# A change to a kernel

A Trainium2 kernel in Tile. Each change is traced through the code before it is run; then its result is given, and at the end why.

## The inputs

The reference program's inputs, by name, type and shape:

~~~text
x: float32 [64, 256, 256]
adj: int32 [64, 256, 256]
L0_gnn_W: float32 [256, 256]
L0_gnn_a: float32 [512, 1]
L0_ffn_W_in: float32 [256, 1160]
L0_ffn_conv_w: float32 [640, 4]
L0_ffn_conv_b: float32 [640]
L0_ffn_dt_bias: float32 [8]
L0_ffn_A_log: float32 [8]
L0_ffn_D: float32 [8]
L0_ffn_norm_w: float32 [512]
L0_ffn_W_out: float32 [512, 256]
L0_ffn_W_lin: float32 [256, 256]
L0_ffn_b_lin: float32 [256]
L1_gnn_adj: float32 [1]
L1_gnn_weight: float32 [4, 256, 256]
L1_gnn_bias: float32 [256]
L1_ffn_gate_w: float32 [256, 8]
L1_ffn_gate_b: float32 [8]
L1_ffn_w1: float32 [8, 256, 1024]
L1_ffn_b1: float32 [8, 1024]
L1_ffn_w2: float32 [8, 1024, 256]
L1_ffn_b2: float32 [8, 256]
~~~

## The kernel

This version passes the check below. Parts that the changes do not touch are left out, as marked.

~~~python
import math
from contextlib import ExitStack
import concourse.bass as bass
import concourse.tile as tile
from concourse import mybir
from concourse._compat import with_exitstack
from concourse.masks import make_identity
F32 = mybir.dt.float32
F32R = mybir.dt.float32r
BF16 = mybir.dt.bfloat16
I32 = mybir.dt.int32
AF = mybir.ActivationFunctionType
ALU = mybir.AluOpType
AX = mybir.AxisListType
PSUM = bass.MemoryType.PSUM
DRAM = bass.MemoryType.DRAM
P = 128
NEG_BIG = -9.0e15
FAR = float(1 << 20)
EXP_BITS = 0x7F800000
@with_exitstack
def gnn_mamba_rgcn_moe(ctx: ExitStack, tc: tile.TileContext, a: dict, out: bass.AP):
    nc = tc.nc
    x, adj = a["x"], a["adj"]
    B, N, D = x.shape
    assert N == 256 and D == 256 and B % 2 == 0
    T = B * N
    NG = B // 2
    NH = a["L0_ffn_A_log"].shape[0]
    DI = a["L0_ffn_norm_w"].shape[0]
    DPROJ = a["L0_ffn_W_in"].shape[1]
    R = a["L1_gnn_weight"].shape[0]
    E, _, F = a["L1_ffn_w1"].shape
    NCT = DI // P
    NFT = F // P
    CAP = max(1, math.ceil(1.25 * T / E))
    ST = -(-CAP // P)
    CAPP = ST * P
    assert ST % 4 == 0
    NB = ST // 4
    NBLK = E * NB
    EPS = 1e-5
    def row(ap):
        return ap.rearrange("(o d) -> o d", o=1)
    ctx.enter_context(nc.allow_non_contiguous_dma("small parameter vectors"))
    const = ctx.enter_context(tc.tile_pool(name="const", bufs=1))
    dram = ctx.enter_context(tc.tile_pool(name="dram", bufs=1, space=DRAM))
    x3d = dram.tile([T, D], F32, name="x3d")
    slots = dram.tile([E * CAPP, 4], F32, name="slots")
    b1d = dram.tile([E, P, NFT], F32, name="b1d")
    ident = const.tile([P, P], F32, name="ident")
    make_identity(nc, ident)
    tri = const.tile([P, 3, P], F32, name="tri")
# ... lines 54 to 59 left out
    trif = tri.rearrange("p k c -> p (k c)")
    upper, ones_pp = tri[:, 0, :], tri[:, 1, :]
    ones_col = tri[:, 1, 0:1]
    tri_b = const.tile([P, 2, P], BF16, name="tri_b")
    nc.vector.tensor_copy(tri_b, tri[:, 0:2, :])
    ident_b = const.tile([P, P], BF16, name="ident_b")
    nc.vector.tensor_copy(ident_b, ident)
    mhalf = const.tile([P, 4], F32, name="mhalf")
    nc.gpsimd.memset(mhalf, -0.5)
    iota_i = const.tile([P, E], I32, name="iota_i")
    nc.gpsimd.iota(iota_i, pattern=[[1, E]], base=0, channel_multiplier=0)
    iota_e = const.tile([P, E], F32, name="iota_e")
    nc.vector.tensor_copy(iota_e, iota_i)
    tok_i = const.tile([P, T // P], I32, name="tok_i")
    nc.gpsimd.iota(tok_i, pattern=[[P, T // P]], base=0, channel_multiplier=1)
    tok = const.tile([P, T // P], F32, name="tok")
    nc.vector.tensor_copy(tok, tok_i)
    work = const.tile([1, 2, NBLK], I32, name="work")
    count = const.tile([1, 1], I32, name="count")
    pass1 = ctx.enter_context(ExitStack())
    wts = pass1.enter_context(tc.tile_pool(name="wts", bufs=1))
    DG, DQ = D + E, D + E + NH
    DA = DQ + 2
    WX = DA + E + NH
    wx = wts.tile([P, 2, WX], F32, name="wx")
    win = wts.tile([P, 2, DPROJ], F32, name="win")
    nc.scalar.dma_start(out=win, in_=a["L0_ffn_W_in"].rearrange("(k p) o -> p k o", p=P))
    wrel = wts.tile([P, R, 2, DG], F32, name="wrel")
# ... lines 88 to 91 left out
    gb = wts.tile([P, E], F32, name="gb")
    nc.scalar.dma_start(out=gb, in_=row(a["L1_ffn_gate_b"]).broadcast_to([P, E]))
    blin = wts.tile([P, DG], F32, name="blin")
    nc.scalar.dma_start(out=blin[:, 0:D], in_=row(a["L0_ffn_b_lin"]).broadcast_to([P, D]))
    brel = wts.tile([P, DG], F32, name="brel")
    nc.scalar.dma_start(out=brel[:, 0:D], in_=row(a["L1_gnn_bias"]).broadcast_to([P, D]))
    dtb = wts.tile([P, NH], F32, name="dtb")
    nc.scalar.dma_start(out=dtb, in_=row(a["L0_ffn_dt_bias"]).broadcast_to([P, NH]))
    aneg = wts.tile([P, NH], F32, name="aneg")
# ... lines 101 to 103 left out
    dch = wts.tile([P, NCT], F32, name="dch")
# ... lines 105 to 109 left out
    cw = wts.tile([P, NCT + 1, 4], F32, name="cw")
    nc.sync.dma_start(out=cw, in_=a["L0_ffn_conv_w"].rearrange("(c p) k -> p c k", p=P))
    nc.vector.tensor_scalar(cw, cw, 0.5, None, ALU.mult)
    cb = wts.tile([P, NCT + 1], F32, name="cb")
    nc.sync.dma_start(out=cb, in_=a["L0_ffn_conv_b"].rearrange("(c p) -> p c", p=P))
    nc.vector.tensor_scalar(cb, cb, 0.5, None, ALU.mult)
    wf = wts.tile([P, NCT, DG], F32, name="wf")
    with tc.tile_pool(name="prep", bufs=1) as prep, tc.tile_pool(
        name="prep_ps", bufs=2, space=PSUM
    ) as prep_ps:
        def centred(dst, src, n):
            ps = prep_ps.tile([P, 512], F32, tag="ps", name="ps")
            for k in range(2):
                nc.tensor.matmul(
                    ps[:, :n], lhsT=ones_pp, rhs=src[:, k, :], start=(k == 0), stop=(k == 1)
                )
            for k in range(2):
                nc.vector.scalar_tensor_tensor(
                    dst[:, k, :], ps[:, :n], -1.0 / D, src[:, k, :], ALU.mult, ALU.add
                )
        def projected(dst, src, n):
            for k in range(2):
                ps = prep_ps.tile([P, 512], F32, tag="ps", name="ps")
# ... lines 133 to 136 left out
                srcT = prep.tile([P, 2 * P], F32, tag="srcT", name="srcT", bufs=2)
                nc.vector.tensor_copy(srcT, ps[:, : 2 * P])
                ps = prep_ps.tile([P, 512], F32, tag="ps", name="ps")
# ... lines 140 to 145 left out
        w0 = prep.tile([P, 2, D], F32, name="w0")
        nc.sync.dma_start(out=w0, in_=a["L0_gnn_W"].rearrange("(k p) o -> p k o", p=P))
        gq0 = prep.tile([P, 2, E + NH], F32, name="gq0")
# ... lines 149 to 158 left out
        for vec, dst in (("L0_ffn_b_lin", blin), ("L1_gnn_bias", brel)):
            col = prep.tile([P, 2], F32, tag="col", name="col", bufs=2)
            nc.sync.dma_start(out=col, in_=a[vec].rearrange("(k p) -> p k", p=P))
            ps = prep_ps.tile([P, 512], F32, tag="ps", name="ps")
# ... lines 163 to 168 left out
        av = prep.tile([P, 2, D], F32, name="av")
# ... lines 170 to 174 left out
        prod = prep.tile([P, 4, D], F32, name="prod")
# ... lines 176 to 181 left out
        nw = prep.tile([P, NCT], F32, name="nw")
        nc.sync.dma_start(out=nw, in_=a["L0_ffn_norm_w"].rearrange("(c p) -> p c", p=P))
        wo = prep.tile([P, NCT, D], F32, name="wo")
        nc.sync.dma_start(out=wo, in_=a["L0_ffn_W_out"].rearrange("(c p) d -> p c d", p=P))
        wl = prep.tile([P, 2, DG], F32, name="wl")
        nc.sync.dma_start(out=wl[:, :, 0:D], in_=a["L0_ffn_W_lin"].rearrange("(k p) d -> p k d", p=P))
        projected(wl[:, :, D:DG], wl[:, :, 0:D], E)
        woT = prep.tile([P, 2, DI], F32, name="woT")
        for k in range(2):
            ps = prep_ps.tile([P, DI], F32, tag="ps", name="ps")
# ... lines 192 to 196 left out
        for c in range(NCT):
            ps = prep_ps.tile([P, DG], F32, tag="ps", name="ps")
# ... lines 199 to 204 left out
        b1r = prep.tile([E * NFT, P], F32, name="b1r")
        nc.sync.dma_start(out=b1r, in_=a["L1_ffn_b1"].rearrange("e (k p) -> (e k) p", p=P))
        ps = prep_ps.tile([P, E * NFT], F32, tag="ps", name="ps")
        nc.tensor.transpose(ps, b1r, ident[: E * NFT, : E * NFT])
        b1t = prep.tile([P, E, NFT], F32, name="b1t")
        nc.vector.tensor_copy(b1t.rearrange("p e k -> p (e k)"), ps)
        nc.sync.dma_start(out=b1d.rearrange("e p k -> p e k"), in_=b1t)
    def moments(pool, src, n):
        st = pool.tile([P, 4, 6], F32, tag="st", name="st")
        mv = pool.tile([P, 4, 2], F32, tag="mv", name="mv")
        ve = pool.tile([P, 4], F32, tag="ve", name="ve")
        rs = pool.tile([P, 4], F32, tag="rs", name="rs")
        for j in range(n):
            nc.vector.bn_stats(st[:, j, :], src[:, j, :])
        for j in range(n):
            nc.vector.bn_aggr(mv[:, j, :], st[:, j, :])
        nc.vector.tensor_scalar(ve[:, :n], mv[:, :n, 1], EPS, None, ALU.add)
        nc.gpsimd.tensor_tensor(rs[:, :n], ve[:, :n], mhalf[:, :n], ALU.pow)
        return mv, ve, rs
    def layernorm(pool, src, dst, n):
        mv, ve, rs = moments(pool, src, n)
        for j in range(n):
            nc.vector.tensor_scalar(
                dst[:, j, :], src[:, j, :], mv[:, j, 0:1], rs[:, j : j + 1],
                ALU.subtract, ALU.mult,
            )
        return rs
    def transposed(ps_pool, src, dst, n):
        for k in range(2):
            ps = ps_pool.tile([P, 512], F32, tag="ps", name="ps")
            for j in range(n):
                nc.tensor.transpose(
                    ps[:, j * P : (j + 1) * P], src[:, j, k * P : (k + 1) * P], ident
                )
            nc.scalar.copy(dst[:, k, : n * P], ps[:, : n * P])
# ... lines 240 to 243 left out
    xp = pass1.enter_context(tc.tile_pool(name="xp", bufs=3))
    ap1 = pass1.enter_context(tc.tile_pool(name="ap1", bufs=1))
    two = pass1.enter_context(tc.tile_pool(name="two", bufs=2))
    sm = pass1.enter_context(tc.tile_pool(name="sm", bufs=2))
    dr2 = pass1.enter_context(tc.tile_pool(name="dr2", bufs=2, space=DRAM))
    psp = pass1.enter_context(tc.tile_pool(name="psp", bufs=8, space=PSUM))
    def psum():
        return psp.tile([P, 512], F32, tag="ps", name="ps")
    blank = ap1.tile([P, E * CAPP * 4 // P], F32, tag="wh", name="blank")
    nc.gpsimd.memset(blank, FAR)
    nc.scalar.dma_start(out=slots.rearrange("(p j) w -> p (j w)", p=P), in_=blank)
    seen = sm.tile([P, E], BF16, tag="seen", name="seen", bufs=1)
    nc.vector.memset(seen, 0.0)
    route = {"run": seen}
    def front(g, st):
        js = slice(4 * g, 4 * g + 4)
        xe = st["x"] = xp.tile([P, 4, DQ], F32, tag="x", name="x")
        xt = xe[:, :, 0:D]
        nc.sync.dma_start(out=xt, in_=xv[:, js, :])
        adji = ap1.tile([P, 4, N], I32, tag="adji", name="adji")
        nc.sync.dma_start(out=adji, in_=adjv[:, js, :])
        adjf = st["adjf"] = two.tile([P, 4, N], BF16, tag="adjf", name="adjf")
        nc.scalar.copy(adjf, adji)
        hide = ap1.tile([P, 4, N], F32, tag="hide", name="hide")
        nc.gpsimd.tensor_scalar(hide, adjf, 1.0, 0.0, ALU.min, ALU.max)
        nc.gpsimd.tensor_scalar(hide, hide, -1.0, -NEG_BIG, ALU.add, ALU.mult)
        xT = ap1.tile([P, 2, 512], F32, tag="xnT", name="xT")
        transposed(psp, xt, xT, 4)
        mv, ve, rs = moments(sm, xt, 4)
        sd = sm.tile([P, 4], F32, tag="sd", name="sd")
        nc.gpsimd.tensor_mul(sd, ve, rs)
        yield 1.0, 2.5, 0.8
        wh = ap1.tile([P, 4, WX], F32, tag="wh", name="wh")
        for j in range(4):
            ps = psum()
            for k in range(2):
# ... lines 280 to 282 left out
                )
            nc.scalar.activation(wh[:, j, :], ps[:, :WX], AF.Copy, scale=rs[:, j : j + 1])
            yield 1.05, 0, (0, 1.0)[j == 3]
        nc.gpsimd.tensor_mul(
            xe[:, :, D:DQ], wh[:, :, DA:WX], sd.unsqueeze(2).to_broadcast([P, 4, E + NH])
        )
        ps = psum()
# ... lines 290 to 294 left out
        ev = ap1.tile([P, 4, N], F32, tag="ev", name="ev")
# ... lines 296 to 302 left out
        mx = sm.tile([P, 4], F32, tag="mx", name="mx")
        nc.vector.tensor_add(ev, ev, hide)
        nc.vector.tensor_reduce(mx, ev, AX.X, ALU.max, negate=True)
        den = sm.tile([P, 4], F32, tag="den", name="den")
# ... lines 307 to 311 left out
        rden = sm.tile([P, 4], F32, tag="rden", name="rden")
        nc.vector.reciprocal(rden, den)
        yield 0.5, 3.9, 5.0, True
        eT = ap1.tile([P, 2, 2, N], F32, tag="eT", name="eT")
        for bi in range(2):
            ps = psum()
            for k in range(2):
                for h in range(2):
# ... lines 320 to 323 left out
                    )
            nc.scalar.copy(eT[:, bi, :, :].rearrange("p k n -> p (k n)"), ps)
            yield 0.5, 0, (0, 0.7)[bi]
        for j in range(4):
# ... lines 328 to 337 left out
            yield 0.95, 1.1
        xn = ap1.tile([P, 4, D], F32, tag="xn", name="xn")
        rs = layernorm(sm, xt, xn, 4)
        e3 = [P, 4, NH]
        dv = sm.tile(e3, F32, tag="dv", name="dv")
        nc.vector.tensor_mul(dv, xe[:, :, DG:DQ], rs.unsqueeze(2).to_broadcast(e3))
        nc.vector.tensor_add(dv, dv, dtb.unsqueeze(1).to_broadcast(e3))
        yield 0, 2.5, 1.5, True
        xnT = ap1.tile([P, 2, 512], F32, tag="xnT", name="xnT")
        transposed(psp, xn, xnT, 4)
        xg = xe[:, :, 0:DG]
        nc.vector.tensor_add(xg, xg, blin.unsqueeze(1).to_broadcast([P, 4, DG]))
        yield 1.0, 1.25, 0.8
        u = sm.tile([P, 4, NH], F32, tag="u", name="u")
        nc.vector.scalar_tensor_tensor(u, dv, -1.0, dv, ALU.mult, ALU.min)
        nc.scalar.activation(u, u, AF.Exp)
        s1 = sm.tile([P, 4, NH], F32, tag="s1", name="s1")
# ... lines 355 to 357 left out
        s2 = sm.tile([P, 4, NH], F32, tag="s2", name="s2")
        nc.vector.tensor_mul(s2, s1, s1)
        q1 = sm.tile([P, 4, NH], F32, tag="q1", name="q1")
# ... lines 361 to 365 left out
        dt = st["dt"] = sm.tile([P, 4, NH], F32, tag="dt", name="dt")
        nc.vector.scalar_tensor_tensor(dt, q1, 2.0, dv, ALU.mult, ALU.add)
        da = sm.tile([P, 4, NH], F32, tag="da", name="da")
        nc.vector.tensor_mul(da, dt, aneg.unsqueeze(1).to_broadcast([P, 4, NH]))
        yield 0, 3.5
        gate = st["gate"] = two.tile([P, NCT, 512], F32, tag="gate", name="gate")
        for c in range(NCT):
# ... lines 373 to 378 left out
            th = two.tile([P, 512], F32, tag="th", name="th")
# ... lines 380 to 383 left out
            yield 1.75, 0.7
        ps = psum()
        for bi in range(2):
            nc.tensor.matmul(
                ps[:NH, bi * N : (bi + 1) * N], lhsT=da[:, 2 * bi, :], rhs=trif[:, 0:N],
                start=True, stop=False,
            )
            nc.tensor.matmul(
                ps[:NH, bi * N + P : (bi + 1) * N], lhsT=da[:, 2 * bi + 1, :], rhs=upper,
                start=False, stop=True,
            )
        csT = sm.tile([NH, 512], F32, tag="csT", name="csT", bufs=1)
        nc.scalar.copy(csT, ps[:NH, :])
        csd = dr2.tile([NH, 512], F32, tag="csd", name="csd")
        nc.sync.dma_start(out=csd, in_=csT)
        csr = csd.rearrange("(o h) t -> o h t", o=1)
        dec = st["dec"] = []
        for bi in range(2):
            t0, t1 = bi * N, bi * N + P
            dm = two.tile([P, NH, N + P], F32, tag="dm", name="dm")
            nc.sync.dma_start(
                out=dm[:, :, 0:N], in_=csr[:, :, t0 : t0 + N].broadcast_to([P, NH, N])
            )
            nc.sync.dma_start(
                out=dm[:, :, N:], in_=csr[:, :, t1 : t1 + P].broadcast_to([P, NH, P])
            )
            for k in (0, N):
                nc.gpsimd.affine_select(
                    out=dm[:, :, k : k + P], in_=dm[:, :, k : k + P], compare_op=ALU.is_ge,
                    fill=-1.0e30, base=0, pattern=[[0, NH], [1, P]], channel_multiplier=-1,
                )
            dec.append(dm)
        ps = psum()
        for j in range(4):
            nc.tensor.transpose(
                ps[:, j * NH : (j + 1) * NH], csT[:, j * P : (j + 1) * P], ident[:NH, :NH]
            )
        cs = st["cs"] = sm.tile([P, 4, NH], F32, tag="cs", name="cs")
        nc.scalar.mul(cs.rearrange("p j h -> p (j h)"), ps[:, : 4 * NH], -1.0)
        yield 2.5, 0
        xh = st["xh"] = two.tile([P, NCT, 512], F32, tag="xh", name="xh")
        bm = st["bm"] = two.tile([64, 512], F32, tag="bm", name="bm")
        cm = st["cm"] = two.tile([64, 512], F32, tag="cm", name="cm")
        for c in (NCT, *range(NCT)):
# ... lines 428 to 433 left out
            y = two.tile([P, 512], F32, tag="y", name="y")
# ... lines 435 to 445 left out
            th = two.tile([P, 512], F32, tag="th", name="th")
# ... lines 447 to 458 left out
            yield 1.75, 3.0
    def middle(g, st):
        xe, adjf, dt, cs = st["x"], st["adjf"], st["dt"], st["cs"]
        xt, xg = xe[:, :, 0:D], xe[:, :, 0:DG]
        gate, xh, bm, cm, dec = st["gate"], st["xh"], st["bm"], st["cm"], st["dec"]
        for bi in range(2):
# ... lines 465 to 474 left out
            dm = dec[bi]
            for h in range(NH):
                nc.scalar.activation(
                    dm[:, h, 0:N], dm[:, h, 0:N], AF.Exp, bias=cs[:, 2 * bi, h : h + 1]
                )
                nc.scalar.activation(
                    dm[:, h, N:], dm[:, h, N:], AF.Exp, bias=cs[:, 2 * bi + 1, h : h + 1]
                )
            nc.vector.tensor_mul(
                dm, dm, ps[:, : N + P].unsqueeze(1).to_broadcast([P, NH, N + P])
            )
            yield 0.8, 3.4
        yield 0, 0, 1.0, True
        xdt = ap1.tile([P, 4, DI], F32, tag="xdt", name="xdt")
        for j in range(4):
# ... lines 490 to 499 left out
            yield 0.5, 0.7
        yield 0, 0, 0.3, True
        yg, sq = gate, xh
        for c in range(NCT):
            ps = psum()
            for bi in range(2):
                for q in range(2):
                    h = 2 * c + q
                    o = ps[q * 64 : (q + 1) * 64, :]
                    nc.tensor.matmul(
                        o[:, bi * N : (bi + 1) * N],
                        lhsT=xdt[:, 2 * bi, h * 64 : (h + 1) * 64],
                        rhs=dec[bi][:, h, 0:N], start=True, stop=False,
                    )
                    nc.tensor.matmul(
                        o[:, bi * N + P : (bi + 1) * N],
                        lhsT=xdt[:, 2 * bi + 1, h * 64 : (h + 1) * 64],
                        rhs=dec[bi][:, h, N:], start=False, stop=True,
                    )
            yt = two.tile([P, 512], F32, tag="th", name="yt")
            nc.vector.scalar_tensor_tensor(
                yt, xh[:, c, :], dch[:, c : c + 1], ps, ALU.mult, ALU.add
# ... lines 522 to 526 left out
            yield 1.3, 1.45
        nc.gpsimd.tensor_add(sq[:, 3, :], sq[:, 3, :], sq[:, 1, :])
        adjT = []
        for bi in range(2):
            ps = psp.tile([P, 512], BF16, tag="ps", name="ps")
# ... lines 532 to 538 left out
            at = two.tile([P, 512], F32, tag="adjT", name="adjT")
            nc.scalar.copy(at, ps)
            adjT.append(at)
            yield 0.3, 0
        st["adjT"] = adjT
        yield 0, 0, 0.3, True
        def out_product(j):
            ps = psum()
            for c in range(NCT):
                nc.tensor.matmul(
                    ps[:, :DG], lhsT=yg[:, c, j * P : (j + 1) * P], rhs=wf[:, c, :],
                    start=(c == 0), stop=(c == NCT - 1),
                )
            return ps
        outs = []
        for j in range(2):
            outs.append(out_product(j))
            yield 1.8, 0
        ps = psum()
# ... lines 558 to 562 left out
        r2 = sm.tile([P, 4], F32, tag="r2", name="r2")
        nc.vector.tensor_scalar(r2, ps[:, 0:4], 1.0 / DI, 4.0 * EPS, ALU.mult, ALU.add)
        r2r = sm.tile([P, 4], F32, tag="r2r", name="r2r")
        nc.gpsimd.tensor_tensor(r2r, r2, mhalf, ALU.pow)
        yield 1.0, 0.2
        for j in range(4):
# ... lines 569 to 574 left out
            yield (0, 1.8)[j > 1], 1.1
    def end(g, st):
        js = slice(4 * g, 4 * g + 4)
        xe, adjT = st["x"], st["adjT"]
        xt, xg = xe[:, :, 0:D], xe[:, :, 0:DG]
        xn = ap1.tile([P, 4, D], F32, tag="xn2", name="xn2")
        layernorm(sm, xt, xn, 4)
        xhi = ap1.tile([P, 4, D], F32R, tag="xhi", name="xhi")
        nc.scalar.copy(xhi, xn)
        xlo = ap1.tile([P, 4, D], F32R, tag="xlo", name="xlo")
        nc.vector.tensor_sub(xlo, xn, xhi.bitcast(F32))
        nc.vector.tensor_add(xg, xg, brel.unsqueeze(1).to_broadcast([P, 4, DG]))
        yield 0, 4.4, 2.8, True
        for bi in range(2):
            hr = ap1.tile([P, 2, R, N], F32, tag="hr", name="hr")
            for rp in range(R // 2):
                rel = two.tile([P, 2, 2, N], F32R, tag="rel", name="rel")
# ... lines 592 to 596 left out
                for d in range(2):
# ... lines 598 to 607 left out
                    yield 0.95, 0.45, (0, 0.7)[rp == 1 and d == 1]
            for h in range(2):
# ... lines 610 to 618 left out
                yield 3.6, 1.1
        nc.sync.dma_start(out=x3v[:, js, :], in_=xt)
        nc.sync.dma_start(out=outv[:, js, :], in_=xt)
        meta = sm.tile([P, 4, 4], F32, tag="meta", name="meta")
# ... lines 623 to 627 left out
        lg = sm.tile(e3, F32, tag="lg", name="lg")
        nc.vector.tensor_mul(lg, xe[:, :, D:DG], rs.unsqueeze(2).to_broadcast(e3))
        nc.vector.tensor_add(lg, lg, gb.unsqueeze(1).to_broadcast(e3))
        lmx = sm.tile([P, 4], F32, tag="lmx", name="lmx")
        nc.vector.tensor_reduce(lmx, lg, AX.X, ALU.max)
        nc.vector.tensor_sub(lg, lg, lmx.unsqueeze(2).to_broadcast(e3))
        ex = sm.tile(e3, F32, tag="ex", name="ex")
        nc.scalar.activation(ex, lg, AF.Exp)
        prb = sm.tile([P, 4], F32, tag="prb", name="prb")
# ... lines 637 to 641 left out
        ei = sm.tile([P, 4], F32, tag="ei", name="ei")
        nc.vector.tensor_reduce(ei, lg, AX.X, ALU.min)
        oh = sm.tile(e3, BF16, tag="oh", name="oh")
        nc.vector.tensor_tensor(oh, iob, ei.unsqueeze(2).to_broadcast(e3), ALU.is_equal)
        run = sm.tile([P, 5, E], BF16, tag="run", name="run", bufs=3)
# ... lines 647 to 650 left out
        yield 0, 4.5, 3.0, True
        ps = psum()
# ... lines 653 to 660 left out
        cnt = sm.tile(e3, F32, tag="cnt", name="cnt")
        nc.vector.tensor_mul(cnt, ps[:, : 4 * E].rearrange("p (j e) -> p j e", j=4), oh)
        pos = sm.tile([P, 4], F32, tag="pos", name="pos")
        nc.vector.tensor_reduce(pos, cnt, AX.X, ALU.add)
        far = sm.tile([P, 4], F32, tag="far", name="far")
# ... lines 666 to 668 left out
        sl = sm.tile([P, 4], I32, tag="sl", name="sl")
# ... lines 670 to 677 left out
        yield 0.3, 2.0
    def record():
        stages = (front, middle, end)
        states = [{} for _ in range(NG)]
        at = [0] * NG
        gens = [None] * NG
        ready = [0.0] * NG
        done = [0.0] * NG
        pe = dve = 0.0
        def may_enter(g):
            k = at[g]
            if g and at[g - 1] <= k:
                return False
            return k or ((g < 2 or at[g - 2] > 1) and (g < 3 or at[g - 3] > 2))
        first = 0
        while first < NG:
            best = None
            for g in range(first, min(first + 4, NG)):
                if at[g] == 3 or (gens[g] is None and not may_enter(g)):
                    continue
                key = max(pe, ready[g])
                if best is None or key < best[0]:
                    best = (key, g)
            g = best[1]
            if gens[g] is None:
                gens[g] = stages[at[g]](g, states[g])
            step = next(gens[g], None)
            if step is None:
                gens[g] = None
                at[g] += 1
                if at[g] == 3:
                    states[g].clear()
                while first < NG and at[first] == 3:
                    first += 1
                continue
            cost, after, wait, all_of_it = (*step, 0.0, False)[:4] if len(step) < 4 else step
            begin = best[0]
            if cost:
                pe = begin + cost
            if after:
                dve = done[g] = max(dve, begin + cost) + after
            ready[g] = (max(done[g], begin + cost) if all_of_it else begin + cost) + wait
    record()
    ps = psum()
    nc.tensor.matmul(ps[:, :E], lhsT=tri_b[:, 1, :], rhs=route["run"], start=True, stop=True)
    tot = sm.tile([P, E], F32, tag="tot", name="tot", bufs=1)
    nc.vector.tensor_copy(tot, ps[:, :E])
    nb = sm.tile([P, E], F32, tag="nb", name="nb", bufs=1)
# ... lines 726 to 728 left out
    end_ = sm.tile([P, E], F32, tag="end", name="end", bufs=1)
# ... lines 730 to 732 left out
    blk_i = sm.tile([P, NBLK], I32, tag="blk_i", name="blk_i", bufs=1)
    nc.gpsimd.iota(blk_i, pattern=[[1, NBLK]], base=0, channel_multiplier=0)
    blk = sm.tile([P, NBLK], F32, tag="blk", name="blk", bufs=1)
    nc.vector.tensor_copy(blk, blk_i)
    we = sm.tile([P, NBLK], F32, tag="we", name="we", bufs=1)
    nc.vector.tensor_scalar(we, blk, end_[:, 0:1], None, ALU.is_ge)
    gap = sm.tile([P, E], F32, tag="gap", name="gap", bufs=1)
    nc.vector.tensor_scalar(gap, nb, -1.0, float(NB), ALU.mult, ALU.add)
    wb = sm.tile([P, NBLK], F32, tag="wb", name="wb", bufs=1)
    nc.vector.scalar_tensor_tensor(wb, we, gap[:, 0:1], blk, ALU.mult, ALU.add)
    for e in range(1, E - 1):
        past = sm.tile([P, NBLK], F32, tag="past", name="past")
# ... lines 745 to 752 left out
    et = ctx.enter_context(tc.tile_pool(name="et", bufs=2))
    es = ctx.enter_context(tc.tile_pool(name="es", bufs=4))
    eps = ctx.enter_context(tc.tile_pool(name="eps", bufs=8, space=PSUM))
# ... lines 756 to 759 left out
    SP = mybir.EngineType.SP
    why = "the list is made of block and expert numbers, clamped to their ranges"
    def homes(n, shape, name, dtype=F32):
        return [et.tile(shape, dtype, tag=f"{name}{i}", name=name, bufs=1) for i in range(n)]
# ... lines 764 to 766 left out
    h_b1, h_b2 = homes(2, [P, NFT], "b1"), homes(2, [P, D], "b2")
    def listed(i, which, limit):
        return nc.values_load(
            work[0:1, which, i : i + 1], engines=[SP], min_val=0, max_val=limit - 1,
            skip_runtime_bounds_check_because=why,
        )
    def fetch_slots(i):
        if i < NBLK:
            wb = listed(i, 1, NBLK)
            nc.sync.dma_start(
                out=h_meta[i % 3].rearrange("p j w -> p (j w)"),
                in_=slotv[bass.ds(wb, 1)].rearrange("o p c -> p (o c)"),
            )
    def fetch_weights(i):
        if i < NBLK:
            we = listed(i, 0, E)
# ... lines 783 to 792 left out
            )
    def gather(i):
        if i < NBLK:
            meta, place, xg = h_meta[i % 3], h_place[i % 3], h_xg[i % 3]
            nc.vector.tensor_copy(place[:, 0, :], meta[:, :, 0])
            nc.vector.tensor_scalar(place[:, 1, :], meta[:, :, 0], float(T - 1), None, ALU.min)
            for j in range(4):
                nc.gpsimd.indirect_dma_start(
                    out=xg[:, j, :], out_offset=None, in_=x3d,
                    in_offset=bass.IndirectOffsetOnAxis(ap=place[:, 1, j : j + 1], axis=0),
                )
    def norm(i):
        meta, xg = h_meta[i % 3], h_xg[i % 3]
        xn = et.tile([P, 4, D], F32, tag="xn", name="xn")
        for j in range(4):
            nc.vector.tensor_scalar(
                xn[:, j, :], xg[:, j, :], meta[:, j, 2:3], meta[:, j, 3:4],
                ALU.subtract, ALU.mult,
            )
        return xn
    def experts(i):
        meta, place, xg = h_meta[i % 3], h_place[i % 3], h_xg[i % 3]
        xnT, w1, w2 = h_xnT[i % 2], h_w1[i % 2], h_w2[i % 2]
# ... lines 816 to 819 left out
        hid = et.tile([P, NFT, 512], F32, tag="hid", name="hid")
        for f in range(NFT):
            ps = eps.tile([P, 512], F32, tag="ps", name="ps")
# ... lines 823 to 828 left out
        yv = et.tile([P, 4, D], F32, tag="yv", name="yv")
        for j in range(4):
            ps = eps.tile([P, 512], F32, tag="ps", name="ps")
# ... lines 832 to 840 left out
        fin = et.tile([P, 4, D], I32, tag="fin", name="fin")
# ... lines 842 to 844 left out
        lo = et.tile([P, 4, D], F32, tag="lo", name="lo")
        nc.vector.tensor_scalar(lo, yv, 0.0, 1e4, ALU.is_lt, ALU.mult)
        yf = et.tile([P, 4, D], F32, tag="yf", name="yf")
# ... lines 848 to 871 left out
_INS = [
# ... lines 873 to 877 left out
def kernel(**inputs):
# ... lines 879 to 885 left out
    for name in _INS:
        v = _np.ascontiguousarray(inputs[name])
        arrays[f"in_{name}_dram"] = v
        args[name] = nc.dram_tensor(
            f"in_{name}_dram", v.shape, _mybir.dt.from_np(v.dtype), kind="ExternalInput"
        ).ap()
    out = nc.dram_tensor(
# ... lines 893 to 900 left out
~~~

## The check

Each version is built for the chip and then run in the instruction-level simulator with its race detector on. The run must end, and the outputs must be finite and agree with the reference within bounds. A version can fail by a data race, a semaphore race, a deadlock, NaN or inf, wrong values, a read of memory that it has not written, or a refusal by the build. The simulator fills memory that was never written with NaN and refuses most reads of bytes that still belong to an earlier tile. Tile gives a tile its slot at its first write; tiles of one tag take their slots in the order in which the code first writes them, while other ready work may be reordered; a deadlock over slots is found when the kernel is built.

## Change 1, to the kernel above

~~~diff
--- before.py
+++ after.py
@@ -18,6 +18,7 @@
 NEG_BIG = -9.0e15
 FAR = float(1 << 20)
 EXP_BITS = 0x7F800000
+PE, ACT, DVE = range(3)
 @with_exitstack
 def gnn_mamba_rgcn_moe(ctx: ExitStack, tc: tile.TileContext, a: dict, out: bass.AP):
     nc = tc.nc
@@ -70,6 +71,10 @@
     nc.gpsimd.iota(iota_i, pattern=[[1, E]], base=0, channel_multiplier=0)
     iota_e = const.tile([P, E], F32, name="iota_e")
     nc.vector.tensor_copy(iota_e, iota_i)
+    sel = const.tile([40, 8], F32R, name="sel")
+    nc.gpsimd.memset(sel.bitcast(F32), 0.0)
+    nc.vector.tensor_copy(sel[0:8, :], ident[0:8, 0:8])
+    nc.vector.tensor_copy(sel[32:40, :], ident[0:8, 0:8])
     tok_i = const.tile([P, T // P], I32, name="tok_i")
     nc.gpsimd.iota(tok_i, pattern=[[P, T // P]], base=0, channel_multiplier=1)
     tok = const.tile([P, T // P], F32, name="tok")
@@ -241,38 +246,42 @@
     adjv = adj.rearrange("b (h p) n -> p (b h) n", p=P)
     x3v = x3d.rearrange("(t p) d -> p t d", p=P)
     outv = out.rearrange("b (h p) d -> p (b h) d", p=P)
-    xp = pass1.enter_context(tc.tile_pool(name="xp", bufs=3))
+    xp = pass1.enter_context(tc.tile_pool(name="xp", bufs=4))
     ap1 = pass1.enter_context(tc.tile_pool(name="ap1", bufs=1))
     two = pass1.enter_context(tc.tile_pool(name="two", bufs=2))
     sm = pass1.enter_context(tc.tile_pool(name="sm", bufs=2))
-    dr2 = pass1.enter_context(tc.tile_pool(name="dr2", bufs=2, space=DRAM))
     psp = pass1.enter_context(tc.tile_pool(name="psp", bufs=8, space=PSUM))
     def psum():
         return psp.tile([P, 512], F32, tag="ps", name="ps")
+    halves = []
+    for i in range(2):
+        half = wts.tile([40, 512], F32R, name=f"cs_parts{i}")
+        nc.gpsimd.memset(half.bitcast(F32), 0.0)
+        halves.append(half)
     blank = ap1.tile([P, E * CAPP * 4 // P], F32, tag="wh", name="blank")
     nc.gpsimd.memset(blank, FAR)
     nc.scalar.dma_start(out=slots.rearrange("(p j) w -> p (j w)", p=P), in_=blank)
     seen = sm.tile([P, E], BF16, tag="seen", name="seen", bufs=1)
     nc.vector.memset(seen, 0.0)
     route = {"run": seen}
-    def front(g, st):
+    def attend(g, st):
         js = slice(4 * g, 4 * g + 4)
         xe = st["x"] = xp.tile([P, 4, DQ], F32, tag="x", name="x")
         xt = xe[:, :, 0:D]
         nc.sync.dma_start(out=xt, in_=xv[:, js, :])
         adji = ap1.tile([P, 4, N], I32, tag="adji", name="adji")
         nc.sync.dma_start(out=adji, in_=adjv[:, js, :])
-        adjf = st["adjf"] = two.tile([P, 4, N], BF16, tag="adjf", name="adjf")
+        adjf = st["adjf"] = two.tile([P, 4, N], BF16, tag="adjf", name="adjf", bufs=3)
         nc.scalar.copy(adjf, adji)
-        hide = ap1.tile([P, 4, N], F32, tag="hide", name="hide")
+        hide = ap1.tile([P, 4, N], BF16, tag="hide", name="hide")
         nc.gpsimd.tensor_scalar(hide, adjf, 1.0, 0.0, ALU.min, ALU.max)
         nc.gpsimd.tensor_scalar(hide, hide, -1.0, -NEG_BIG, ALU.add, ALU.mult)
-        xT = ap1.tile([P, 2, 512], F32, tag="xnT", name="xT")
+        xT = ap1.tile([P, 2, 512], F32, tag="xT", name="xT")
         transposed(psp, xt, xT, 4)
         mv, ve, rs = moments(sm, xt, 4)
         sd = sm.tile([P, 4], F32, tag="sd", name="sd")
         nc.gpsimd.tensor_mul(sd, ve, rs)
-        yield 1.0, 2.5, 0.8
+        yield 1.0, 1.2, 2.5, ACT
         wh = ap1.tile([P, 4, WX], F32, tag="wh", name="wh")
         for j in range(4):
             ps = psum()
@@ -282,7 +291,7 @@
                     start=(k == 0), stop=(k == 1),
                 )
             nc.scalar.activation(wh[:, j, :], ps[:, :WX], AF.Copy, scale=rs[:, j : j + 1])
-            yield 1.05, 0, (0, 1.0)[j == 3]
+            yield 1.05, 0.5, 0, (None, ACT)[j == 3]
         nc.gpsimd.tensor_mul(
             xe[:, :, D:DQ], wh[:, :, DA:WX], sd.unsqueeze(2).to_broadcast([P, 4, E + NH])
         )
@@ -311,8 +320,9 @@
             )
         rden = sm.tile([P, 4], F32, tag="rden", name="rden")
         nc.vector.reciprocal(rden, den)
-        yield 0.5, 3.9, 5.0, True
-        eT = ap1.tile([P, 2, 2, N], F32, tag="eT", name="eT")
+        yield 0.5, 2.0, 3.8, DVE
+        yield 0, 2.8, 0.2, ACT
+        eT = ap1.tile([P, 2, 2, N], F32, tag="xT", name="eT")
         for bi in range(2):
             ps = psum()
             for k in range(2):
@@ -323,7 +333,7 @@
                         ident,
                     )
             nc.scalar.copy(eT[:, bi, :, :].rearrange("p k n -> p (k n)"), ps)
-            yield 0.5, 0, (0, 0.7)[bi]
+            yield 0.5, 0.6, 0, (None, ACT)[bi]
         for j in range(4):
             bi, h = divmod(j, 2)
             ps = psum()
@@ -335,19 +345,20 @@
             nc.vector.scalar_tensor_tensor(
                 xe[:, j, :], ps[:, :DQ], rden[:, j : j + 1], xe[:, j, :], ALU.mult, ALU.add
             )
-            yield 0.95, 1.1
+            yield 0.95, 0, 0.5, (None, DVE)[j == 3]
+    def scan(g, st):
+        xe = st["x"]
+        xt, xg = xe[:, :, 0:D], xe[:, :, 0:DG]
         xn = ap1.tile([P, 4, D], F32, tag="xn", name="xn")
         rs = layernorm(sm, xt, xn, 4)
         e3 = [P, 4, NH]
         dv = sm.tile(e3, F32, tag="dv", name="dv")
         nc.vector.tensor_mul(dv, xe[:, :, DG:DQ], rs.unsqueeze(2).to_broadcast(e3))
         nc.vector.tensor_add(dv, dv, dtb.unsqueeze(1).to_broadcast(e3))
-        yield 0, 2.5, 1.5, True
+        yield 0, 0, 5.5, DVE
         xnT = ap1.tile([P, 2, 512], F32, tag="xnT", name="xnT")
         transposed(psp, xn, xnT, 4)
-        xg = xe[:, :, 0:DG]
-        nc.vector.tensor_add(xg, xg, blin.unsqueeze(1).to_broadcast([P, 4, DG]))
-        yield 1.0, 1.25, 0.8
+        yield 1.0, 1.2, 0, ACT
         u = sm.tile([P, 4, NH], F32, tag="u", name="u")
         nc.vector.scalar_tensor_tensor(u, dv, -1.0, dv, ALU.mult, ALU.min)
         nc.scalar.activation(u, u, AF.Exp)
@@ -367,9 +378,10 @@
         nc.vector.scalar_tensor_tensor(dt, q1, 2.0, dv, ALU.mult, ALU.add)
         da = sm.tile([P, 4, NH], F32, tag="da", name="da")
         nc.vector.tensor_mul(da, dt, aneg.unsqueeze(1).to_broadcast([P, 4, NH]))
-        yield 0, 3.5
+        nc.vector.tensor_add(xg, xg, blin.unsqueeze(1).to_broadcast([P, 4, DG]))
+        yield 0, 0.2, 4.2, None
         gate = st["gate"] = two.tile([P, NCT, 512], F32, tag="gate", name="gate")
-        for c in range(NCT):
+        def gated(c):
             ps = psum()
             for k in range(2):
                 nc.tensor.matmul(
@@ -381,50 +393,10 @@
             nc.vector.scalar_tensor_tensor(
                 gate[:, c, :], th, 1.0, ps, ALU.add, ALU.mult
             )
-            yield 1.75, 0.7
-        ps = psum()
-        for bi in range(2):
-            nc.tensor.matmul(
-                ps[:NH, bi * N : (bi + 1) * N], lhsT=da[:, 2 * bi, :], rhs=trif[:, 0:N],
-                start=True, stop=False,
-            )
-            nc.tensor.matmul(
-                ps[:NH, bi * N + P : (bi + 1) * N], lhsT=da[:, 2 * bi + 1, :], rhs=upper,
-                start=False, stop=True,
-            )
-        csT = sm.tile([NH, 512], F32, tag="csT", name="csT", bufs=1)
-        nc.scalar.copy(csT, ps[:NH, :])
-        csd = dr2.tile([NH, 512], F32, tag="csd", name="csd")
-        nc.sync.dma_start(out=csd, in_=csT)
-        csr = csd.rearrange("(o h) t -> o h t", o=1)
-        dec = st["dec"] = []
-        for bi in range(2):
-            t0, t1 = bi * N, bi * N + P
-            dm = two.tile([P, NH, N + P], F32, tag="dm", name="dm")
-            nc.sync.dma_start(
-                out=dm[:, :, 0:N], in_=csr[:, :, t0 : t0 + N].broadcast_to([P, NH, N])
-            )
-            nc.sync.dma_start(
-                out=dm[:, :, N:], in_=csr[:, :, t1 : t1 + P].broadcast_to([P, NH, P])
-            )
-            for k in (0, N):
-                nc.gpsimd.affine_select(
-                    out=dm[:, :, k : k + P], in_=dm[:, :, k : k + P], compare_op=ALU.is_ge,
-                    fill=-1.0e30, base=0, pattern=[[0, NH], [1, P]], channel_multiplier=-1,
-                )
-            dec.append(dm)
-        ps = psum()
-        for j in range(4):
-            nc.tensor.transpose(
-                ps[:, j * NH : (j + 1) * NH], csT[:, j * P : (j + 1) * P], ident[:NH, :NH]
-            )
-        cs = st["cs"] = sm.tile([P, 4, NH], F32, tag="cs", name="cs")
-        nc.scalar.mul(cs.rearrange("p j h -> p (j h)"), ps[:, : 4 * NH], -1.0)
-        yield 2.5, 0
         xh = st["xh"] = two.tile([P, NCT, 512], F32, tag="xh", name="xh")
         bm = st["bm"] = two.tile([64, 512], F32, tag="bm", name="bm")
         cm = st["cm"] = two.tile([64, 512], F32, tag="cm", name="cm")
-        for c in (NCT, *range(NCT)):
+        def convolved(c):
             ps = psum()
             for k in range(2):
                 nc.tensor.matmul(
@@ -456,11 +428,64 @@
                 nc.vector.scalar_tensor_tensor(
                     cm, th[64:128, :], 1.0, y[64:128, :], ALU.add, ALU.mult
                 )
-            yield 1.75, 3.0
-    def middle(g, st):
-        xe, adjf, dt, cs = st["x"], st["adjf"], st["dt"], st["cs"]
+        for c in range(NCT):
+            gated(c)
+            yield 1.8, 0.6, 0.7, None
+        ps = psum()
+        for bi in range(2):
+            nc.tensor.matmul(
+                ps[:NH, bi * N : (bi + 1) * N], lhsT=da[:, 2 * bi, :], rhs=trif[:, 0:N],
+                start=True, stop=False,
+            )
+            nc.tensor.matmul(
+                ps[:NH, bi * N + P : (bi + 1) * N], lhsT=da[:, 2 * bi + 1, :], rhs=upper,
+                start=False, stop=True,
+            )
+        csT = sm.tile([NH, 512], F32, tag="csT", name="csT", bufs=1)
+        nc.scalar.copy(csT, ps[:NH, :])
+        parts = halves[g % 2]
+        nc.scalar.copy(parts[0:NH, :], ps[:NH, :])
+        nc.vector.tensor_sub(parts[32 : 32 + NH, :], csT, parts[0:NH, :].bitcast(F32))
+        yield 1.5, 1.2, 0.6, None
+        convolved(NCT)
+        yield 1.8, 1.4, 3.7, None
+        ps = psum()
+        for j in range(4):
+            nc.tensor.transpose(
+                ps[:, j * NH : (j + 1) * NH], csT[:, j * P : (j + 1) * P], ident[:NH, :NH]
+            )
+        cs = sm.tile([P, 4, NH], F32, tag="cs", name="cs")
+        nc.scalar.mul(cs.rearrange("p j h -> p (j h)"), ps[:, : 4 * NH], -1.0)
+        yield 0.3, 0.2, 0, None
+        dec = st["dec"] = []
+        for c in range(NCT):
+            convolved(c)
+            yield 1.8, 1.4, 3.0, None
+            dm = two.tile([P, 2, 2, N + P], F32, tag="dm", name="dm", bufs=NCT)
+            for q in range(2):
+                h = 2 * c + q
+                ps = psum()
+                nc.tensor.matmul(
+                    ps, lhsT=sel[:, h : h + 1].to_broadcast([40, P]), rhs=parts,
+                    start=True, stop=True,
+                )
+                for bi in range(2):
+                    t0 = bi * N
+                    nc.scalar.activation(
+                        dm[:, q, bi, 0:N], ps[:, t0 : t0 + N], AF.Exp,
+                        bias=cs[:, 2 * bi, h : h + 1],
+                    )
+                    nc.scalar.activation(
+                        dm[:, q, bi, N:], ps[:, t0 + P : t0 + N], AF.Exp,
+                        bias=cs[:, 2 * bi + 1, h : h + 1],
+                    )
+            dec.append(dm)
+            yield 0.6, 3.6, 0, None
+    def mix(g, st):
+        xe, adjf, dt = st["x"], st["adjf"], st["dt"]
         xt, xg = xe[:, :, 0:D], xe[:, :, 0:DG]
         gate, xh, bm, cm, dec = st["gate"], st["xh"], st["bm"], st["cm"], st["dec"]
+        bc = ap1.tile([P, 2, N + P], F32, tag="bc", name="bc")
         for bi in range(2):
             t0, t1 = bi * N, bi * N + P
             ps = psum()
@@ -472,19 +497,8 @@
                 ps[:, N : N + P], lhsT=bm[:, t1 : t1 + P], rhs=cm[:, t1 : t1 + P],
                 start=True, stop=True,
             )
-            dm = dec[bi]
-            for h in range(NH):
-                nc.scalar.activation(
-                    dm[:, h, 0:N], dm[:, h, 0:N], AF.Exp, bias=cs[:, 2 * bi, h : h + 1]
-                )
-                nc.scalar.activation(
-                    dm[:, h, N:], dm[:, h, N:], AF.Exp, bias=cs[:, 2 * bi + 1, h : h + 1]
-                )
-            nc.vector.tensor_mul(
-                dm, dm, ps[:, : N + P].unsqueeze(1).to_broadcast([P, NH, N + P])
-            )
-            yield 0.8, 3.4
-        yield 0, 0, 1.0, True
+            nc.vector.tensor_mul(bc[:, bi, :], ps[:, : N + P], trif)
+            yield 0.8, 0, 0.5, None
         xdt = ap1.tile([P, 4, DI], F32, tag="xdt", name="xdt")
         for j in range(4):
             ps = psum()
@@ -497,10 +511,16 @@
                 ps.rearrange("p (h q) -> p h q", h=NH),
                 dt[:, j, :].unsqueeze(2).to_broadcast([P, NH, DI // NH]),
             )
-            yield 0.5, 0.7
-        yield 0, 0, 0.3, True
+            yield 0.5, 0, 0.7, None
         yg, sq = gate, xh
         for c in range(NCT):
+            dm = dec[c]
+            nc.vector.scalar_tensor_tensor(
+                dm.rearrange("p q b l -> p q (b l)"), dm.rearrange("p q b l -> p q (b l)"), 1.0,
+                bc.rearrange("p b l -> p (b l)").unsqueeze(1).to_broadcast([P, 2, 2 * (N + P)]),
+                ALU.min, ALU.mult,
+            )
+            yield 0, 0, 1.75, DVE
             ps = psum()
             for bi in range(2):
                 for q in range(2):
@@ -509,22 +529,22 @@
                     nc.tensor.matmul(
                         o[:, bi * N : (bi + 1) * N],
                         lhsT=xdt[:, 2 * bi, h * 64 : (h + 1) * 64],
-                        rhs=dec[bi][:, h, 0:N], start=True, stop=False,
+                        rhs=dm[:, q, bi, 0:N], start=True, stop=False,
                     )
                     nc.tensor.matmul(
                         o[:, bi * N + P : (bi + 1) * N],
                         lhsT=xdt[:, 2 * bi + 1, h * 64 : (h + 1) * 64],
-                        rhs=dec[bi][:, h, N:], start=False, stop=True,
-                    )
-            yt = two.tile([P, 512], F32, tag="th", name="yt")
+                        rhs=dm[:, q, bi, N:], start=False, stop=True,
+                    )
+            yt = xh[:, c, :]
             nc.vector.scalar_tensor_tensor(
-                yt, xh[:, c, :], dch[:, c : c + 1], ps, ALU.mult, ALU.add
+                yt, yt, dch[:, c : c + 1], ps, ALU.mult, ALU.add
             )
             nc.vector.tensor_mul(yg[:, c, :], yt, gate[:, c, :])
             nc.scalar.activation(sq[:, c, :], yg[:, c, :], AF.Square)
             if c % 2:
                 nc.gpsimd.tensor_add(sq[:, c, :], sq[:, c, :], sq[:, c - 1, :])
-            yield 1.3, 1.45
+            yield 1.5, 0.6, 1.4, None
         nc.gpsimd.tensor_add(sq[:, 3, :], sq[:, 3, :], sq[:, 1, :])
         adjT = []
         for bi in range(2):
@@ -539,9 +559,9 @@
             at = two.tile([P, 512], F32, tag="adjT", name="adjT")
             nc.scalar.copy(at, ps)
             adjT.append(at)
-            yield 0.3, 0
+            yield 0.3, 0.6, 0, None
         st["adjT"] = adjT
-        yield 0, 0, 0.3, True
+        yield 0, 0, 0, DVE
         def out_product(j):
             ps = psum()
             for c in range(NCT):
@@ -553,7 +573,7 @@
         outs = []
         for j in range(2):
             outs.append(out_product(j))
-            yield 1.8, 0
+            yield 1.8, 0, 0, None
         ps = psum()
         for j in range(4):
             nc.tensor.matmul(
@@ -564,7 +584,7 @@
         nc.vector.tensor_scalar(r2, ps[:, 0:4], 1.0 / DI, 4.0 * EPS, ALU.mult, ALU.add)
         r2r = sm.tile([P, 4], F32, tag="r2r", name="r2r")
         nc.gpsimd.tensor_tensor(r2r, r2, mhalf, ALU.pow)
-        yield 1.0, 0.2
+        yield 0.5, 0, 0.2, None
         for j in range(4):
             if j > 1:
                 outs.append(out_product(j))
@@ -572,8 +592,8 @@
                 xg[:, j, :], outs[j][:, :DG], r2r[:, j : j + 1], xg[:, j, :],
                 ALU.mult, ALU.add,
             )
-            yield (0, 1.8)[j > 1], 1.1
-    def end(g, st):
+            yield (0, 1.8)[j > 1], 0, 0.5, (None, DVE)[j == 3]
+    def relate(g, st):
         js = slice(4 * g, 4 * g + 4)
         xe, adjT = st["x"], st["adjT"]
         xt, xg = xe[:, :, 0:D], xe[:, :, 0:DG]
@@ -584,7 +604,8 @@
         xlo = ap1.tile([P, 4, D], F32R, tag="xlo", name="xlo")
         nc.vector.tensor_sub(xlo, xn, xhi.bitcast(F32))
         nc.vector.tensor_add(xg, xg, brel.unsqueeze(1).to_broadcast([P, 4, DG]))
-        yield 0, 4.4, 2.8, True
+        yield 0, 0, 5.2, DVE
+        yield 0, 1.05, 2.5, DVE
         for bi in range(2):
             hr = ap1.tile([P, 2, R, N], F32, tag="hr", name="hr")
             for rp in range(R // 2):
@@ -605,7 +626,7 @@
                     nc.scalar.copy(
                         hr[:, d, 2 * rp : 2 * rp + 2, :].rearrange("p r n -> p (r n)"), ps
                     )
-                    yield 0.95, 0.45, (0, 0.7)[rp == 1 and d == 1]
+                    yield 0.95, 0.6, 0.45, (None, ACT)[rp == 1 and d == 1]
             for h in range(2):
                 j = 2 * bi + h
                 ps = psum()
@@ -616,7 +637,7 @@
                         rhs=wrel[:, r, d, :], start=(i == 0), stop=(i == 2 * R - 1),
                     )
                 nc.vector.tensor_add(xg[:, j, :], ps[:, :DG], xg[:, j, :])
-                yield 3.6, 1.1
+                yield 3.6, 0, 0.42, (None, DVE)[j == 3]
         nc.sync.dma_start(out=x3v[:, js, :], in_=xt)
         nc.sync.dma_start(out=outv[:, js, :], in_=xt)
         meta = sm.tile([P, 4, 4], F32, tag="meta", name="meta")
@@ -648,7 +669,7 @@
         for j in range(4):
             nc.vector.tensor_add(run[:, j + 1, :], run[:, j, :], oh[:, j, :])
         route["run"] = run[:, 4, :]
-        yield 0, 4.5, 3.0, True
+        yield 0, 0.3, 7.5, DVE
         ps = psum()
         nc.tensor.matmul(
             ps[:, : 4 * E], lhsT=tri_b[:, 0, :], rhs=oh.rearrange("p j e -> p (j e)"),
@@ -675,48 +696,50 @@
                 in_=meta[:, j, :], in_offset=None,
                 bounds_check=E * CAPP - 1, oob_is_err=False,
             )
-        yield 0.3, 2.0
+        yield 0.3, 0, 1.3, None
     def record():
-        stages = (front, middle, end)
+        stages = (attend, scan, mix, relate)
+        last = len(stages)
         states = [{} for _ in range(NG)]
         at = [0] * NG
         gens = [None] * NG
         ready = [0.0] * NG
-        done = [0.0] * NG
-        pe = dve = 0.0
+        free = [0.0, 0.0, 0.0]
         def may_enter(g):
             k = at[g]
             if g and at[g - 1] <= k:
                 return False
-            return k or ((g < 2 or at[g - 2] > 1) and (g < 3 or at[g - 3] > 2))
+            if k == 0:
+                return (g < 4 or at[g - 4] == last) and (g < 3 or at[g - 3] > 2)
+            return k > 1 or g < 2 or at[g - 2] > 2
         first = 0
         while first < NG:
             best = None
-            for g in range(first, min(first + 4, NG)):
-                if at[g] == 3 or (gens[g] is None and not may_enter(g)):
+            for g in range(first, min(first + 5, NG)):
+                if at[g] == last or (gens[g] is None and not may_enter(g)):
                     continue
-                key = max(pe, ready[g])
+                key = max(free[0], ready[g])
                 if best is None or key < best[0]:
                     best = (key, g)
-            g = best[1]
+            begin, g = best
             if gens[g] is None:
                 gens[g] = stages[at[g]](g, states[g])
             step = next(gens[g], None)
             if step is None:
                 gens[g] = None
                 at[g] += 1
-                if at[g] == 3:
+                if at[g] == last:
                     states[g].clear()
-                while first < NG and at[first] == 3:
+                while first < NG and at[first] == last:
                     first += 1
                 continue
-            cost, after, wait, all_of_it = (*step, 0.0, False)[:4] if len(step) < 4 else step
-            begin = best[0]
-            if cost:
-                pe = begin + cost
-            if after:
-                dve = done[g] = max(dve, begin + cost) + after
-            ready[g] = (max(done[g], begin + cost) if all_of_it else begin + cost) + wait
+            *costs, until = step
+            ends, t = [begin] * 3, begin
+            for k, cost in enumerate(costs):
+                if cost:
+                    t = free[k] = max(free[k], t) + cost
+                ends[k] = t
+            ready[g] = ends[0] if until is None else ends[until] + 0.3
     record()
     ps = psum()
     nc.tensor.matmul(ps[:, :E], lhsT=tri_b[:, 1, :], rhs=route["run"], start=True, stop=True)
~~~

### Trace

1. The diff in order.
 - `PE, ACT, DVE = range(3)`: indices for the recording model.
 - `sel` [40, 8] F32R in `const`.
 - `xp` bufs 3 to 4; `dr2` and its DRAM trip removed; `cs_parts0/1` [40, 512] F32R in `wts`.
 - `front` becomes `attend` and `scan`. `adjf` bufs 3, `hide` BF16, `xT` and `eT` share tag `xT`, the `blin` add moves later.
 - Decay: `csT` is split into `parts`, spread by a matmul with `sel`, and Exp writes `dm` [P, 2, 2, 384], bufs=NCT. The `affine_select` goes.
 - `mix`: `bc` = scores times `trif`; `dm` becomes min(dm, 1) times `bc`; `yt` is now `xh[:, c, :]`.
 - `relate`, `record`: new yields of four values, new `may_enter`.

2. Sizes. `sq[:, 3, :]` is the last pair, so NCT = 4, DI = 512, and `h = 2 * c + q` gives NH = 8. `L1_ffn_w1` [8, 256, 1024] gives E = 8, so DG = 264, DQ = 272, DA = 274, WX = 290. `rp == 1` as the last trip gives R = 4.

3. `sel`: is every row written before the matmul reads it? The memset covers rows 0..39, then rows 0..7 and 32..39 receive `ident[0:8, 0:8]`, made earlier. Rows 8..31 stay zero. For h = 5 column 5 has ones in rows 5 and 37. Starts 0 and 32 are quadrant starts, and each copy has one input.

4. `parts`: `nc.scalar.copy(parts[0:NH, :], ps[:NH, :])` gives the rounded part, and `tensor_sub(parts[32 : 32 + NH, :], csT, parts[0:NH, :].bitcast(F32))` gives the rest. Both SBUF inputs of the subtraction start in quadrant 0, so the Trainium skill's VectorE rule on inputs in different quadrants is met. Rows 8..31 hold the memset zeros, so no NaN enters the K = 40 sum. Product row h is hi + lo = csT[h], on all 128 output partitions. The output is 512 fp32, one bank. `halves[g % 2]` is rewritten by scan g+2; it is the same tile, so Tile orders that write behind the reads of scan g.

5. Decay indices. `ps[:, t0 : t0 + N]` with bias `cs[:, 2 * bi]` is −cs at source s in the first 128; `ps[:, t0 + P : t0 + N]` is the old t1..t1+P with `2 * bi + 1`. For bi = 1: columns 256..511 and 384..511. This matches the removed code. The rhs slices `dm[:, q, bi, 0:N]` and `N:` agree with that layout.

6. Is the causal mask still applied? `bc` multiplies by `trif`, 384 wide: `upper`, ones, and a third block whose contents are in left-out lines 54 to 59. The mask is right if that block is `upper`; the printed lines do not show it. The first two blocks are used as upper and ones by the `da` matmul.

7. Without `affine_select`, Exp sees cs[t] − cs[s] for t < s. `da` is negative, so this is positive and may exceed 88 over 127 steps, giving inf. Then `ALU.min` with 1.0 runs before `ALU.mult`, so inf becomes 1, and 1 times the masked 0 is 0. No inf times 0 is formed. Valid entries are at most 1 up to rounding, so the clamp costs nothing. Whether an inf stored in `dm` occurs depends on A_log and dt values not printed, and it does not reach an output.

8. In-place `yt`: stt writes `xh[:, c, :]` from itself element by element, `yg` reads it, and Square then overwrites the same slice through `sq`. Tile orders these by access history. `sq[:, c - 1, :]` is final by the time the odd c adds it.

9. Lifetimes against bufs. `xp` 4: attend needs `at[g - 4] == last`. `adjf` 3, last read in mix: `at[g - 3] > 2`. `gate`, `xh`, `bm`, `cm`, `dt` with 2: scan needs `at[g - 2] > 2`. `csT`, `xn`, `xnT` are confined to scan, and `at[g - 1] <= k` keeps scans apart. `xT` is read by `wh` and earlier matmuls before `eT` is written in the same generator.

10. `dm` has four slots, all of one group. Scan g+1 may be recorded while mix g is unfinished. Could its `dm` writes, holding PSUM tiles, starve mix g? Scan g+1 enters only with mix g−1 done and scan g ended, so mix g is free to enter by then, and equal keys go to the lower g. Trial run: mix records c = 0 near 6 us, c = 1 near 15, c = 2 near 24, c = 3 near 31. Scan g+1 needs its 5.5 us wait, the 4.2 us step, four gates, the cumulative sum and two convolutions, so its first `dm` falls near 28, after c = 2. Each later `dm` follows by about 2.4 us or more. A late c = 3 would leave one `dm` blocked with two PSUM tiles of eight, and mix g still gets a bank.

11. `record`: every printed yield has four values, so `*costs, until` gives three costs. Is `best` ever None? For `first`, all predecessors are at 4, so each clause of `may_enter` holds.

12. Space per partition. `const` about 4,300. `wts`: 2,320 + 9,280 + 8,448 + 2,264 + 4,224 + 4,096 = 30,632 (DPROJ taken as 1,160). `xp` 17,408. `ap1`: eight of 4,096, plus 2,048 + 4,640 + 3,072 + 8,192 + 8,192 = 58,912. `two`: 6,144 + 16,384 + 4,096 + 16,384 + 8,192 + 4,096 + 24,576 + 4,096 + 8,192 = 92,160. Together about 203,400. `sm` is about 7,700 with `csT` 2,048. That makes about 211,100 against the about 208 KiB that the Trainium skill's SBUF page gives as usable. It is tight, and tiles in left-out lines could eat some of the roughly 1,700 bytes left.

13. `hide` in BF16: 0/1, then 0 or about −9e15 rounded. Added to F32 `ev`, it still drives Exp to zero. The moved `blin` add touches columns 0..263 after layernorm read `xt`; `dv` uses columns 264..271, untouched.

14. Operands. GpSimd touches only SBUF in the added memsets. ScalarE reads PSUM with a [P, 1] SBUF bias. The stationary `sel[:, h : h + 1].to_broadcast([40, P])` has step 0; the Trainium skill does not forbid it.

15. Weighing. No certain fault was found. Remaining risks are an inf in `dm` counted on the way, the thin SBUF margin, and the unseen third block of `tri`. The riskiest new access is the unmasked Exp into `dm`, closed by `ALU.min, ALU.mult` against the `trif`-masked `bc`. The forecast is that the version will pass.

Verdict before the run: it passes the check (chance of passing: 69 in 100).

### Result

The version produced NaN or inf.

~~~text
NonfiniteError: dt.float32@ps_662_set:[[512, 128], [1, 256]]_acted has 2196 nonfinite elements, 6.70166015625%
~~~

## Trying a fix

Steps 7 and 15 name it: Exp without `affine_select`. The message's `ps_662_set`, 128 by 256, fits the `0:N` activation; 2196 of 32768 elements are its 6.70166015625%. `ALU.min` in `mix` comes after Exp's checked result. The exponent needs capping first; the `N:` slice has the same slip.

~~~diff
--- before.py
+++ after.py
@@ -472,12 +472,13 @@
                 for bi in range(2):
                     t0 = bi * N
-                    nc.scalar.activation(
-                        dm[:, q, bi, 0:N], ps[:, t0 : t0 + N], AF.Exp,
-                        bias=cs[:, 2 * bi, h : h + 1],
-                    )
-                    nc.scalar.activation(
-                        dm[:, q, bi, N:], ps[:, t0 + P : t0 + N], AF.Exp,
-                        bias=cs[:, 2 * bi + 1, h : h + 1],
-                    )
+                    nc.vector.tensor_scalar(
+                        dm[:, q, bi, 0:N], ps[:, t0 : t0 + N],
+                        cs[:, 2 * bi, h : h + 1], 0.0, ALU.add, ALU.min,
+                    )
+                    nc.vector.tensor_scalar(
+                        dm[:, q, bi, N:], ps[:, t0 + P : t0 + N],
+                        cs[:, 2 * bi + 1, h : h + 1], 0.0, ALU.add, ALU.min,
+                    )
+                    nc.scalar.activation(dm[:, q, bi, :], dm[:, q, bi, :], AF.Exp)
             dec.append(dm)
             yield 0.6, 3.6, 0, None
~~~

Every exponent is at most 0 before Exp, so the result lies between 0 and 1; valid causal entries change only by rounding. Masking still rests on `trif` in `mix`. No tile or byte is added, and the yields and recording order stay. The remaining risks are the order of `dm` slots now first written on VectorE, the mixed pointer and immediate operands, and a second fault hidden by the first, such as the unseen third block of `tri`. Chance of passing: 85 in 100.

The patched version passed the check.

The run confirms that capping both slices' exponents at 0 before Exp is enough for the check; neither slice was tested alone, and the patched version was not run on a chip. The patch cures the fault and keeps the change. It gives up Exp straight from PSUM: Exp now waits for two VectorE instructions, which the yield `0.6, 3.6, 0, None` does not count. With results at most 1, `ALU.min` in `mix` is redundant. The other printed Exp of `scan` is already capped by `ALU.min`; left-out lines of `scan` could hold more.

## Why change 1 failed

The check lists "NaN or inf" as a failure, and the message shows that an activation's own result is tested: an inf on the way fails. In the kernel before the change, `affine_select` with `fill=-1.0e30` stood before Exp, so masked entries became 0.

On a chip (not run) the output is likely unharmed: `ALU.min` with 1.0 would cap inf before `ALU.mult` with the masked `bc`.

The trace in hindsight. Step 7 found the overflow and closed it with "it does not reach an output". That assumed only outputs are tested, while the check lists "NaN or inf" without limiting it to outputs. A clamp at 1.0 that valid entries do not need beyond rounding showed that positive arguments were expected. The dt and A_log values were not printed, so the overflow could be rated likely, not certain. Step 15 repeated the risk and still forecast a pass.

A small slip in step 12: `gb`, `blin`, `brel`, `dtb`, `aneg`, `dch`, `cw` and `cb` come to 2324 bytes, not 2264. The version was built and ran, so space did not decide. The pass of the patched version also answers step 6 as far as the check goes: it would likely have failed with a wrong third block of `tri`.

To carry over. When a mask that stood before an Exp is moved behind it, bound the Exp's argument on the masked entries too: under a check that tests intermediate results, a later min or zero mask does not excuse an inf.
